# A change to a kernel

A Trainium2 kernel in raw Bass. Each change is traced through the code before it is run; then its result is given, and at the end why.

## The inputs

The reference program's inputs, by name, type and shape:

~~~text
x: float32 [16, 64, 128]
ctx_1024: float32 [16, 1601, 128]
mask_BxS2_bk0: bool [16, 1601]
L0_xattn_Wq: float32 [128, 1024]
L0_xattn_Wkv: float32 [128, 2048]
L0_xattn_Wo: float32 [1024, 128]
L0_xattn_ln1_w: float32 [128]
L0_xattn_ln1_b: float32 [128]
L0_xattn_ln2_w: float32 [128]
L0_xattn_ln2_b: float32 [128]
L0_attn_norm_w: float32 [128]
L0_attn_norm_b: float32 [128]
L0_attn_W_in: float32 [128, 256]
L0_attn_W_gate: float32 [128, 256]
L0_attn_W_dt: float32 [256, 256]
L0_attn_b_dt: float32 [256]
L0_attn_W_B: float32 [256, 16]
L0_attn_W_C: float32 [256, 16]
L0_attn_A_log: float32 [256, 16]
L0_attn_W_out: float32 [256, 128]
L0_ffn_g1: float32 [128]
L0_ffn_g2: float32 [128]
L0_ffn_Wq: float32 [128, 128]
L0_ffn_Wkc: float32 [32, 128]
L0_ffn_Wvc: float32 [32, 128]
L0_ffn_Wo: float32 [128, 128]
L0_ffn_Wr: float32 [8, 128]
L0_ffn_expert_bias: float32 [8]
L0_ffn_sW1: float32 [128, 128]
L0_ffn_sW2: float32 [128, 128]
L0_ffn_sW3: float32 [128, 128]
L0_ffn_eW1: float32 [8, 128, 128]
L0_ffn_eW2: float32 [8, 128, 128]
L0_ffn_eW3: float32 [8, 128, 128]
L1_xattn_g1: float32 [128]
L1_xattn_b1: float32 [128]
L1_xattn_g2: float32 [128]
L1_xattn_b2: float32 [128]
L1_xattn_Wq: float32 [128, 1024]
L1_xattn_Wkv: float32 [128, 2048]
L1_xattn_Wout: float32 [1024, 128]
L1_attn_in_proj_w: float32 [512, 128]
L1_attn_conv_w: float32 [256, 1, 4]
L1_attn_conv_b: float32 [256]
L1_attn_A_log: float32 [4]
L1_attn_dt_w: float32 [4, 256]
L1_attn_dt_b: float32 [4]
L1_attn_B_w: float32 [256, 256]
L1_attn_C_w: float32 [256, 256]
L1_attn_D: float32 [4]
L1_attn_ln_w: float32 [256]
L1_attn_ln_b: float32 [256]
L1_attn_out_proj_w: float32 [128, 256]
L1_ffn_w_gate: float32 [352, 128]
L1_ffn_w_up: float32 [352, 128]
L1_ffn_w_down: float32 [128, 352]
~~~

## The kernel

This version passes the check below. Parts that the changes do not touch are left out, as marked.

~~~python
from contextlib import ExitStack
import numpy as np
import concourse.bass as bass
from concourse import mybir
F32 = mybir.dt.float32
F16 = mybir.dt.float16
BF16 = mybir.dt.bfloat16
U8 = mybir.dt.uint8
U32 = mybir.dt.uint32
I32 = mybir.dt.int32
ALU = mybir.AluOpType
ACT = mybir.ActivationFunctionType
AX = mybir.AxisListType
P = 128
B, L, D = 16, 64, 128
TOK = B * L
NT = TOK // P
PAIRS = B // 2
S = 1601
CT = S // P
TAIL = S - CT * P
KT = CT + 1
H, DH = 16, 64
INNER = H * DH
# ... lines 25 to 30 stand in the diff
LN_EPS = 1e-5
RMS_EPS = 1e-6
class Steps:
    def __init__(self, eng, sem, base=0):
        self.eng, self.sem, self.base, self.n = eng, sem, base, 0
    def mark(self, ins):
        self.n += 1
        return ins.then_inc(self.sem, 1)
    def wait(self):
        self.eng.wait_ge(self.sem, self.base + self.n)
    def link(self, ins):
        self.mark(ins)
        self.wait()
# ... lines 44 to 66 left out
def keep_clock(pe, bank, ident, n):
    for _ in range(n):
        pe.matmul(bank[:, 0:P], ident[:, :], ident[:, :], start=True, stop=True)
def constants(nc, glob, name):
    ident, fold = glob["ident"], glob["fold"]
    made = glob["sem"](f"{name}_made")
    with nc.Block() as block:
        @block.gpsimd
        def _(pool):
            pool.memset(ident[:, :], 0.0).then_inc(made, 1)
            pool.wait_ge(made, 1)
            pool.affine_select(out=ident[:, :], in_=ident[:, :], compare_op=ALU.not_equal, fill=1.0, base=0,
                               pattern=[[-1, P]], channel_multiplier=1).then_inc(made, 1)
            pool.wait_ge(made, 2)
            pool.affine_select(out=fold[:, :], in_=ident[:, :], compare_op=ALU.not_equal, fill=-1.0, base=-(P - 1),
                               pattern=[[0, P]], channel_multiplier=1).then_inc(made, 1)
            pool.wait_ge(made, 3)
def cross_attention(nc, glob, name, ctx_dram, mask_dram, w_dram):
    masked = mask_dram is not None
    ident, fold, xres = glob["ident"], glob["fold"], glob["xres"]
    with ExitStack() as st:
        def sb(n, shape, dt=F32):
            return st.enter_context(nc.sbuf_tensor(f"{name}_{n}", shape, dt))
        def sem(n):
            return glob["sem"](f"{name}_{n}")
        psum = st.enter_context(nc.psum_tensor(f"{name}_psum", [P, 8, 512], F32))
# ... lines 93 to 135 left out
        def context_stats(v, wait, n, par, i, part):
# ... lines 137 to 143 left out
            elif part == 4:
                if not (isinstance(n, int) and n == 0):
                    wait(v, xt_ready, n)
                wait(v, norm_steps, steps.base + steps.n)
                for j in range(KT):
                    steps.mark(v.bn_aggr(xmv[:, j, :], xstats[:, j, :]))
            else:
                steps.wait()
# ... lines 152 to 156 left out
        def context_normal(pool, wait, n, par):
            if not (isinstance(n, int) and n == 0):
                pool.wait_ge(x16_ready, n)
            wait(pool, norm_steps, (n + 1) * NORM_STEPS)
# ... lines 161 to 166 left out
        with ExitStack() as pre:
            def tmp(n, shape, dt=F32):
                return pre.enter_context(nc.sbuf_tensor(f"{name}_{n}", shape, dt))
# ... lines 170 to 174 left out
            stats, mv = tmp("stats", [P, NT, 6]), tmp("mv", [P, NT, 2])
# ... lines 176 to 214 left out
            with nc.Block() as block:
# ... lines 216 to 234 left out
                def _(pe):
# ... lines 236 to 245 left out
                    def turned(n, src):
                        item(n, [(1, src[:, g * P:(g + 1) * P], ident[:, :]) for g in range(8)])
# ... lines 248 to 280 left out
                def _(act):
                    for n in range(N_PREP):
                        if n in by_act:
                            act.wait_ge(prep_ready, n + 1)
                            out, src = copy_of(n, by_act[n])
                            act.activation(out, src, ACT.Copy).then_inc(prep_act, 1)
                        elif n == LATX:
                            act.wait_ge(prep_ready, n + 1)
                            act.activation(latT_hi[:, :], slot_of(n), ACT.Copy).then_inc(latT_hi_ready, 1)
                            act.wait_ge(lnT_ready, 1)
                            act.activation(lnT_hi[:, :], lnT[:, :], ACT.Copy).then_inc(lnT_hi_ready, 1)
                        elif n in halved:
                            act.wait_ge(prep_ready, n + 1)
                            k = halved[n] - 1
                            act.activation(heads_of(qk_hi[k // 2], 8 * (k % 2)), by_heads(n), ACT.Copy).then_inc(qk_hi_ready, 1)
                @block.gpsimd
                def _(pool):
                    if not masked:
                        pool.memset(xt[:, :, D - 1:D], 1.0).then_inc(ones_ready, 1)
                    pool.wait_ge(lat_ready, 2)
                    pool.tensor_copy(lat_hi[:, :, :], latx[:, :, :]).then_inc(lat16_ready, 1)
                    pool.wait_ge(lat16_ready, 1)
                    pool.tensor_tensor(lat_lo[:, :, :], latx[:, :, :], lat_hi[:, :, :], ALU.subtract).then_inc(lat16_ready, 1)
                    if not masked:
                        pool.wait_ge(ones_ready, 1)
                        context_normal(pool, wait_for, 0, 0)
                @block.vector
                def _(v):
# ... lines 309 to 311 left out
                    steps.wait()
# ... lines 313 to 318 left out
                    steps.wait()
# ... lines 320 to 324 left out
                    steps.wait()
                    v.tensor_copy(latx[:, :, 0:D - 1], lat[:, :, 0:D - 1]).then_inc(lat_ready, 1)
                    v.memset(latx[:, :, D - 1:D], 1.0).then_inc(lat_ready, 1)
                    for n in range(N_PREP):
# ... lines 329 to 335 left out
                        elif n == LATX:
                            v.wait_ge(latT_hi_ready, 1)
                            v.tensor_tensor(latT_lo[:, :], slot_of(n), latT_hi[:, :], ALU.subtract).then_inc(latT_lo_ready, 1)
                            v.wait_ge(lnT_hi_ready, 1)
                            v.tensor_tensor(lnT_lo[:, :], lnT[:, :], lnT_hi[:, :], ALU.subtract).then_inc(prep_done, 1)
                        elif n in halved:
                            k = halved[n] - 1
                            v.wait_ge(qk_hi_ready, k + 1)
                            v.tensor_tensor(heads_of(qk_lo[k // 2], 8 * (k % 2)), by_heads(n), heads_of(qk_hi[k // 2], 8 * (k % 2)),
                                            ALU.subtract).then_inc(qk_lo_ready, 1)
                        for b, part in STATS_WITH.get(n, ()):
                            context_stats(v, wait_for, b, b, 0, part)
        attention_loop(nc, glob, name, st, sb, sem, psum, locals(), mask_dram, context_stats, context_normal)
# ... lines 349 to 353 left out
def attention_loop(nc, glob, name, st, sb, sem, psum, held, mask_dram, context_stats, context_normal):
    ident, xres = glob["ident"], glob["xres"]
# ... lines 356 to 359 left out
    NC_ = HL // P
# ... lines 361 to 492 left out
        at, w = a * 1024 + 512 * bank, min(4, KT - 8 * a - 4 * bank) * P
# ... lines 494 to 516 left out
    with nc.Block() as block:
# ... lines 518 to 822 left out
        def _(v):
# ... lines 824 to 828 left out
            def consume(at, item):
# ... lines 830 to 865 left out
                elif kind == "turn":
# ... lines 867 to 870 left out
                    turned = aux[0:NC_, 0:P].unsqueeze(1).to_broadcast([NC_, 2, P])
# ... lines 872 to 932 left out
def selective_scan(nc, glob, w):
    name, ident, xres = "ssm", glob["ident"], glob["xres"]
# ... lines 935 to 939 left out
    with ExitStack() as st:
        def sb(n, shape, dt=F32):
            return st.enter_context(nc.sbuf_tensor(f"{name}_{n}", shape, dt))
        def sem(n):
            return glob["sem"](f"{name}_{n}")
        psum = st.enter_context(nc.psum_tensor(f"{name}_psum", [P, 8, 512], F32))
        slot = [psum[:, 2 * k:2 * k + 2, :].rearrange("p a b -> p (a b)") for k in range(4)]
# ... lines 947 to 950 left out
        stats, mv = sb("stats", [P, NT, 6]), sb("mv", [P, NT, 2])
        roots, rt, rv = (sb(n, [P, 2, NT]) for n in ("roots", "rt", "rv"))
        r1, r2 = roots[:, 0, :], roots[:, 1, :]
        u, xn = sb("u", [P, NT, D]), sb("xn", [P, NT, D])
# ... lines 955 to 964 left out
        steps_v, norm_ready, turned, xnT_ready = (sem(n) for n in ("steps_v", "norm_ready", "turned", "xnT_ready"))
        in_turned, inT_ready, fold_made, fold_ready = (sem(n) for n in ("in_turned", "inT_ready", "fold_made", "fold_ready"))
        dt_made, dt_exp, dt_ln, dt_ready, bc_made, bc_ready = (sem(n) for n in ("dt_made", "dt_exp", "dt_ln", "dt_ready", "bc_made", "bc_ready"))
        z_made, dtz_ready, gate_made, gate_copied, gate_ready = (sem(n) for n in ("z_made", "dtz_ready", "gate_made", "gate_copied", "gate_ready"))
# ... lines 969 to 973 left out
        gated, out_made, res_ready = sem("gated"), sem("out_made"), sem("res_ready")
# ... lines 975 to 992 left out
        with nc.Block() as block:
# ... lines 994 to 1100 left out
            def _(act):
                act.activation(pick[:, :, :], ident[0:2 * N, 0:N].unsqueeze(2).to_broadcast([2 * N, N, P]), ACT.Copy).then_inc(pick_ready, 1)
                act.wait_ge(in_turned, 1)
                act.activation(W_inT[:, :], slot[2][:, 0:DI], ACT.Copy).then_inc(inT_ready, 1)
# ... lines 1105 to 1107 left out
                act.activation(W_fold[:, :], slot[3][:, 0:WIDE], ACT.Copy).then_inc(fold_ready, 1)
                act.wait_ge(vec_in, 48)
                act.wait_ge(turned, 1)
                act.activation(xnT[:, :], slot[0], ACT.Identity, scale=vec[:, 0:1], bias=vec[:, 1:2]).then_inc(xnT_ready, 1)
# ... lines 1112 to 1115 left out
                act.activation(bc[:, :], slot[3][0:2 * N, :], ACT.Copy).then_inc(bc_ready, 1)
# ... lines 1117 to 1121 left out
                def body(o):
                    for k in range(KH):
                        if o.first:
                            act.wait_ge(dt_ready, k + 1)
                        for c in range(HALVES):
                            if not (o.first and k == 0):
                                act.wait_ge(state_ready, o.states(k, c - 1))
                            act.activation(decay[c], dt[k][:, half(c)], ACT.Exp, scale=A[:, k, o.s:o.s + 1]).then_inc(decay_ready, 1)
                    if o.first:
                        for k in range(KH):
                            act.wait_ge(gate_made, k + 1)
                            act.activation(gate[k][:, :], slot[k], ACT.Copy).then_inc(gate_copied, 1)
                states(body)
                for k in range(KH):
                    act.wait_ge(gate_copied, k + 1)
                    act.activation(gate[k][:, :], gate[k][:, :], ACT.Silu).then_inc(gate_ready, 1)
            @block.vector
            def _(v):
# ... lines 1140 to 1177 left out
                v.wait_ge(gate_ready, KH)
# ... lines 1179 to 1184 left out
                for c in range(HALVES):
                    v.wait_ge(out_made, c + 1)
                    steps.mark(v.tensor_tensor(res[:, half(c)], res[:, half(c)], slot[2][:, half(c)], ALU.add))
                steps.wait()
def expert_block(nc, glob, w):
    name, ident, xres = "moe", glob["ident"], glob["xres"]
    NE, TOP, NH, DK = 8, 2, 4, 32
    Q, K4, VR, O, UP, GATED, DOWN = 0, 1, 2, 3, 4, 4 + 1 + NE, 4 + 2 * (1 + NE)
    NW = 4 + 3 * (1 + NE)
    GT = 4
# ... lines 1195 to 1197 left out
    with ExitStack() as st:
        def sb(n, shape, dt=F32):
            return st.enter_context(nc.sbuf_tensor(f"{name}_{n}", shape, dt))
        def sem(n):
            return glob["sem"](f"{name}_{n}")
        psum = st.enter_context(nc.psum_tensor(f"{name}_psum", [P, 8, 512], F32))
        slot = [psum[:, 2 * k:2 * k + 2, :].rearrange("p a b -> p (a b)") for k in range(4)]
        W, WT = sb("W", [P, NW, D]), sb("WT", [P, NW, D])
        vec, bias_r = sb("vec", [P, 2]), sb("bias_r", [P, NE])
        stats, mv = sb("stats", [P, NT, 6]), sb("mv", [P, NT, 2])
        roots, rt, rv = (sb(n, [P, 2, NT]) for n in ("roots", "rt", "rv"))
        r1, r2 = roots[:, 0, :], roots[:, 1, :]
# ... lines 1210 to 1224 left out
        (counted, heads_in, up_in, gated_in, down_in, bias_in, steps_v, norm_ready, turned, wt_made, wt_ready, nxT_ready) = (
            sem(n) for n in ("counted", "heads_in", "up_in", "gated_in", "down_in", "bias_in", "steps_v", "norm_ready", "turned", "wt_made", "wt_ready", "nxT_ready"))
# ... lines 1227 to 1232 left out
        (up_made, gated_made, silu_ready, hid_ready, down_made, added, res_ready) = (
            sem(n) for n in ("up_made", "gated_made", "silu_ready", "hid_ready", "down_made", "added", "res_ready"))
        def scores(g):
            return psum[:, 0:NH, g * GT * L:(g + 1) * GT * L].rearrange("p h (t c) -> p t h c", c=L)
        with nc.Block() as block:
            @block.sync
            def _(sp):
                sp.dma_start(W[:, Q, :], w["Wq"]).then_inc(heads_in, 16)
                for h in range(NH):
                    sp.dma_start(W[DK * h:DK * h + DK, K4, :], w["Wkc"]).then_inc(heads_in, 16)
                sp.dma_start(W[0:DK, VR, :], w["Wvc"]).then_inc(heads_in, 16)
                sp.dma_start(W[DK:WR, VR, :], w["Wr"]).then_inc(heads_in, 16)
                sp.dma_start(W[:, O, :], w["Wo"]).then_inc(heads_in, 16)
                for k, n in enumerate(("g1", "g2")):
                    sp.dma_start(vec[:, k:k + 1], w[n].rearrange("(d o) -> d o", o=1)).then_inc(heads_in, 16)
                for at, s, e, loaded in ((UP, "sW1", "eW1", up_in), (GATED, "sW3", "eW3", gated_in), (DOWN, "sW2", "eW2", down_in)):
                    sp.dma_start(W[:, at, :], w[s]).then_inc(loaded, 16)
                    sp.dma_start(W[:, at + 1:at + 1 + NE, :], w[e].rearrange("e f d -> f e d")).then_inc(loaded, 16)
                sp.dma_start(bias_r[:, :], w["expert_bias"].rearrange("(o e) -> o e", o=1).to_broadcast([P, NE])).then_inc(bias_in, 16)
            HEADS_IN = 16 * (2 + 1 + NH + 3)
            @block.gpsimd
            def _(pool):
                pool.iota(number[:, :], pattern=[[1, NE]], base=0, channel_multiplier=0).then_inc(counted, 1)
                pool.wait_ge(x1_ready, GROUPS)
                pool.tensor_tensor(xres[:, :, :], xres[:, :, :], u[:, :, :], ALU.add).then_inc(res_ready, 1)
            @block.tensor
            def _(pe):
# ... lines 1260 to 1264 left out
                def weights(n, dst):
                    for k, j in enumerate(WT_ITEMS[n]):
                        rows = WR if j == VR else P
                        ins = pe.transpose(dst[:, k * P:k * P + rows], W[0:rows, j, :], ident[0:rows, 0:rows])
                    ins.then_inc(wt_made, 1)
# ... lines 1270 to 1275 left out
                ins.then_inc(turned, 1)
# ... lines 1277 to 1304 left out
                def turn(g):
                    pe.wait_ge(probs_ready, g + 1)
                    for t in range(GT):
                        for k in range(NH // 2):
                            at = (2 * t + k) * P
                            ins = pe.transpose(slot[g][:, at:at + P], probs[g][:, t, 2 * k:2 * k + 2, :].rearrange("p h c -> p (h c)"), ident[:, :])
                    ins.then_inc(pT_made, 1)
# ... lines 1312 to 1363 left out
            def _(act):
                def weights(n, src):
                    items = WT_ITEMS[n]
                    act.wait_ge(wt_made, n + 1)
                    if n == 0:
                        act.activation(WT[:, 0:VR, :].rearrange("p j d -> p (j d)"), src[:, 0:VR * P], ACT.Copy)
                        act.activation(WT[:, VR, 0:WR], src[:, VR * P:VR * P + WR], ACT.Copy)
                        act.activation(WT[:, O, :], src[:, O * P:(O + 1) * P], ACT.Copy).then_inc(wt_ready, 1)
                    else:
                        act.activation(WT[:, items[0]:items[-1] + 1, :].rearrange("p j d -> p (j d)"), src[:, 0:len(items) * P], ACT.Copy).then_inc(wt_ready, 1)
                def exps(g):
                    act.wait_ge(less_ready, g + 1)
                    act.activation(less[g][:, :, :, :], less[g][:, :, :, :], ACT.Exp, scale=float(1.0 / np.sqrt(np.float32(DK)))).then_inc(exp_ready, 1)
                weights(0, slot[0])
                act.wait_ge(turned, 1)
                act.activation(nxT[:, :], slot[1], ACT.Copy, scale=vec[:, 0:1]).then_inc(nxT_ready, 1)
                act.wait_ge(q_made, 1)
                act.activation(qT[:, :], slot[2], ACT.Copy).then_inc(q_ready, 1)
                act.wait_ge(v_made, 1)
                act.activation(vals[:, :, :, :].rearrange("p t b d -> p (t b d)"), slot[2][:, 0:2 * NT * DK], ACT.Copy).then_inc(v_ready, 1)
# ... lines 1384 to 1389 left out
                act.activation(probsT[0][:, :, :, :].rearrange("p t k c -> p (t k c)"), slot[0], ACT.Copy).then_inc(pT_ready, 1)
                for g in range(GROUPS):
                    act.wait_ge(ho_made, g + 1)
                    act.activation(heads_outT[g][:, :], psum[:, 4 + g, :], ACT.Copy).then_inc(ho_ready, 1)
                act.wait_ge(xf_turned, 1)
                act.activation(xfT[:, :], slot[0], ACT.Copy, scale=vec[:, 1:2]).then_inc(xfT_ready, 1)
                for e in range(NE + 1):
# ... lines 1397 to 1401 left out
                    act.wait_ge(up_made, e + 1)
                    if e > 1:
                        act.wait_ge(hid_ready, e - 1)
                    act.activation(act_a[e % 2][:, :], slot[0], ACT.Silu).then_inc(silu_ready, 1)
            @block.vector
            def _(v):
# ... lines 1408 to 1419 left out
                for g in range(GROUPS):
                    steps.link(v.tensor_reduce(mxs[g][:, :, :], scores(g), AX.X, ALU.max))
                    v.tensor_tensor(less[g][:, :, :, :], scores(g), mxs[g][:, :, :].unsqueeze(3).to_broadcast(blocks), ALU.subtract).then_inc(less_ready, 1)
# ... lines 1423 to 1429 left out
                for g in range(GROUPS):
                    v.wait_ge(o_made, g + 1)
                    part = u[:, g * GT:(g + 1) * GT, :].rearrange("p t d -> p (t d)")
                    v.tensor_tensor(part, part, psum[:, 6 + g, :], ALU.add).then_inc(x1_ready, 1)
# ... lines 1434 to 1470 left out
                v.tensor_tensor(lg[:, :, :], lg[:, :, :], col[0][:, :].unsqueeze(2).to_broadcast(wide), ALU.subtract).then_inc(rw_less, 1)
# ... lines 1472 to 1477 left out
                steps.wait()
                for t in range(NT):
                    steps.mark(v.max_index(place[:, t, :], best[:, t, :], rw[:, t, :]))
                v.tensor_tensor(col[0][:, :], best[:, :, 1], best[:, :, 0], ALU.subtract).then_inc(top_less, 1)
                steps.wait()
# ... lines 1483 to 1492 left out
                steps.wait()
# ... lines 1494 to 1501 left out
def three_parts(v, steps, src, parts, rest, high, ready):
    v.wait_ge(high, 1)
    for g in (1, 2):
        r = slice(32 * g, 32 * g + 32)
        steps.mark(v.tensor_tensor(rest[r, :], src[r, :], parts[r, :], ALU.subtract))
    steps.wait()
    for g in (1, 2):
        r = slice(32 * g, 32 * g + 32)
        ins = steps.mark(v.tensor_copy(parts[r, :], rest[r, :]))
    steps.wait()
# ... lines 1512 to 1518 stand in the diff
    IN, OUT, BW, CW = 0, 4, 6, 10
    NW = 14
    DW = NW * P
    PR = NT // 2
    with ExitStack() as st:
        def sb(n, shape, dt=F32):
            return st.enter_context(nc.sbuf_tensor(f"{name}_{n}", shape, dt))
        def sem(n):
            return glob["sem"](f"{name}_{n}")
        psum = st.enter_context(nc.psum_tensor(f"{name}_psum", [P, 8, 512], F32))
        slot = [psum[:, 2 * k:2 * k + 2, :].rearrange("p a b -> p (a b)") for k in range(4)]
# ... lines 1530 to 1533 left out
        until, after, unseen = sb("until", [P, P]), sb("after", [P, P]), sb("unseen", [P, P])
        stats, mv = sb("stats", [P, NT, 6]), sb("mv", [P, NT, 2])
        r1, rt, rv = (sb(n, [P, NT]) for n in ("r1", "rt", "rv"))
        u, uT = sb("u", [P, NT, D]), sb("uT", [P, TOK])
        xc, xs, zs = ([sb(f"{n}{k}", [P, TOK]) for k in range(KH)] for n in ("xc", "xs", "zs"))
        bT, cT = ([sb(f"{n}{k}", [P, TOK]) for k in range(KH)] for n in ("bT", "cT"))
        dt, dneg, dtA = (sb(n, [P, NT, NH]) for n in ("dt", "dneg", "dtA"))
        xtok, xdt, xskip = (sb(n, [P, NT, NH, L]) for n in ("xtok", "xdt", "xskip"))
        seg_lhs = [sb(f"seg_lhs{k}", [P, 8, P]) for k in range(2)]
        decay = [sb(f"decay{k}", [P, 1024]) for k in range(2)]
# ... lines 1544 to 1549 stand in the diff
                             "z_made", "conv_steps", "conv_ready", "xs_ready", "zs_ready", "b_made", "c_made", "bc_ready_a", "bc_ready_v",
                             "dt_made", "dneg_ready", "dt_exp", "dt_ln", "A_exp"))
        (dt_ready, xtok_made, xtok_ready, xdt_ready, skip_ready, seg_ready, seg_made, decay_ready, g_made, mix_ready, y_made, y_ready,
         yn_ready, y_turned, yl_ready, yg_ready, out_made) = (
            sem(n) for n in ("dt_ready", "xtok_made", "xtok_ready", "xdt_ready", "skip_ready", "seg_ready", "seg_made", "decay_ready", "g_made",
                             "mix_ready", "y_made", "y_ready", "yn_ready", "y_turned", "yl_ready", "yg_ready", "out_made"))
# ... lines 1556 to 1559 left out
        with nc.Block() as block:
            @block.sync
            def _(sp):
                sp.dma_start(W[:, IN:IN + 4, :], w["in_proj_w"].rearrange("(k p) d -> p k d", p=P)).then_inc(matrices_in, 16)
                sp.dma_start(W[:, OUT:OUT + 2, :], w["out_proj_w"].rearrange("p (k d) -> p k d", d=P)).then_inc(matrices_in, 16)
                for at, n in ((BW, "B_w"), (CW, "C_w")):
                    for m in range(KH):
                        sp.dma_start(W[:, at + 2 * m:at + 2 * m + 2, :], w[n][m * P:(m + 1) * P, :].rearrange("p (k d) -> p k d", d=P)).then_inc(matrices_in, 16)
                sp.dma_start(dtw[:, :], w["dt_w"]).then_inc(matrices_in, 16)
                sp.dma_start(conv_w[:, :, :], w["conv_w"].rearrange("(k p) o c -> p k (o c)", p=P)).then_inc(vectors_in, 16)
                sp.dma_start(conv_b[:, :], w["conv_b"].rearrange("(k p) -> p k", p=P), allow_slow_non_contiguous=True).then_inc(vectors_in, 16)
                for dst, n in ((ln_w, "ln_w"), (ln_b, "ln_b")):
# ... lines 1572 to 1580 stand in the diff
                steps.mark(pool.affine_select(out=until[:, :], in_=until[:, :], compare_op=ALU.is_ge, fill=0.0, base=0, pattern=[[1, P]], channel_multiplier=-1))
                steps.mark(pool.affine_select(out=after[:, :], in_=after[:, :], compare_op=ALU.is_gt, fill=0.0, base=0, pattern=[[-1, P]], channel_multiplier=1))
                steps.link(pool.affine_select(out=unseen[:, :], in_=unseen[:, :], compare_op=ALU.is_ge, fill=-1e30, base=0, pattern=[[1, P]], channel_multiplier=-1))
                pool.memset(until[0:L, L:P], 0.0)
                pool.memset(unseen[0:L, L:P], -1e30).then_inc(masks_ready, 1)
                pool.wait_ge(xtok_ready, 2)
                pool.wait_ge(vectors_in, VECTORS_IN)
                pool.tensor_tensor(xskip[:, :, :, :],
                                   xtok[:, :, :, :], skip[:, :].unsqueeze(1).unsqueeze(3).to_broadcast([P, NT, NH, L]), ALU.mult).then_inc(skip_ready, 1)
            @block.tensor
            def _(pe):
                keep_clock(pe, slot[3], ident, 24)
# ... lines 1593 to 1604 left out
                ins.then_inc(turned, 1)
# ... lines 1606 to 1613 left out
                pe.wait_ge(uT_ready, 1)
# ... lines 1615 to 1660 left out
                def outputs(n):
# ... lines 1662 to 1666 left out
                    for t in range(2):
                        for h in range(NH):
                            ins = pe.matmul(psum[:, 2 * (n % 2), t * DI + h * L:t * DI + (h + 1) * L], mix[n % 2][:, place(t, h)],
                                            xdt[:, 2 * n + t, h, :], start=True, stop=True)
                    ins.then_inc(y_made, 1)
                pairs(0)
                segments(0)
                for n in range(PR):
                    if n + 1 < PR:
# ... lines 1676 to 1683 stand in the diff
                    ins.then_inc(y_turned, 1)
                keep_clock(pe, slot[1], ident, 10)
                pe.wait_ge(yg_ready, 2)
# ... lines 1687 to 1689 left out
                ins.then_inc(out_made, 1)
            @block.scalar
            def _(act):
# ... lines 1693 to 1695 left out
                act.activation(WT[:, 0:6, :].rearrange("p j d -> p (j d)"), slot[0][:, 0:6 * P], ACT.Copy).then_inc(wt_ready, 1)
                act.activation(dtwT[:, :, :].rearrange("p k h -> p (k h)"), slot[0][:, 6 * P:6 * P + KH * NH], ACT.Copy).then_inc(wt_ready, 1)
                act.wait_ge(turned, 1)
                act.activation(uT[:, :], slot[2], ACT.Copy).then_inc(uT_ready, 1)
                for k in range(KH):
                    act.wait_ge(conv_ready, k + 1)
                    act.activation(xs[k][:, :], xc[k][:, :], ACT.Silu, bias=conv_b[:, k:k + 1]).then_inc(xs_ready, 1)
                for k in range(KH):
                    act.wait_ge(z_made, k + 1)
                    act.activation(zs[k][:, :], slot[1 + k], ACT.Silu).then_inc(zs_ready, 1)
                act.wait_ge(b_made, 1)
                act.activation(bT[0][:, :], slot[3], ACT.Copy).then_inc(bc_ready_a, 1)
                act.wait_ge(c_made, 1)
                act.activation(cT[0][:, :], slot[1], ACT.Copy).then_inc(bc_ready_a, 1)
# ... lines 1710 to 1713 left out
                for g in range(2):
                    act.wait_ge(xtok_made, g + 1)
                    act.activation(xtok[:, 4 * g:4 * g + 4, :, :].rearrange("p t h c -> p (t h c)"), slot[g], ACT.Copy).then_inc(xtok_ready, 1)
                for n in range(PR):
                    act.wait_ge(seg_made, n + 1)
# ... lines 1719 to 1724 stand in the diff
            @block.vector
            def _(v):
                steps = Steps(v, steps_v)
                normal_stats(v, steps, xres, stats, mv)
                var = mv[:, :, 1:2].rearrange("p t o -> p (t o)")
                steps.link(v.tensor_scalar(rv[:, :], var, LN_EPS, None, ALU.add))
                rsqrt(v, steps, r1[:, :], rv[:, :], rt[:, :])
                for t in range(NT):
                    ins = v.tensor_scalar(u[:, t, :], xres[:, t, :], mv[:, t, 0:1], r1[:, t:t + 1], ALU.subtract, ALU.mult)
# ... lines 1734 to 1737 left out
                for k in range(KH):
# ... lines 1739 to 1741 left out
                    steps.link(v.tensor_scalar(dst, src, conv_w[:, k, DC - 1:DC], None, ALU.mult))
                    for s in range(1, DC):
                        ins = v.scalar_tensor_tensor(dst[:, :, s:L], src[:, :, 0:L - s], conv_w[:, k, DC - 1 - s:DC - s], dst[:, :, s:L], ALU.mult, ALU.add)
# ... lines 1745 to 1750 stand in the diff
                v.tensor_copy(cT[1][:, :], slot[2]).then_inc(bc_ready_v, 1)
                v.wait_ge(dt_made, 1)
                wide = [P, NT, NH]
# ... lines 1754 to 1803 left out
                v.wait_ge(out_made, 1)
                res = xres[:, :, :].rearrange("p t d -> p (t d)")
                steps.link(v.tensor_tensor(res, res, slot[0], ALU.add))
def quantize(v, steps, x, big, xn, scale, rinv):
    shape = list(x.shape)
    steps.link(v.tensor_reduce(scale, x, AX.X, ALU.max, apply_absolute_value=True))
    steps.link(v.tensor_scalar(scale, scale, 1.0 / 6.0, 1e-12, ALU.mult, ALU.max))
    steps.link(v.reciprocal(rinv, scale))
    steps.link(v.tensor_scalar(rinv, rinv, 1.0 - 2.0 ** -23, None, ALU.mult))
    steps.link(v.tensor_tensor(xn, x, rinv.unsqueeze(2).to_broadcast(shape), ALU.mult))
    steps.link(v.tensor_scalar(big.bitcast(I32), xn.bitcast(I32), 0x7F800000, None, ALU.bitwise_and))
    steps.link(v.tensor_scalar(big, big, 1.0, 0.5 * 1.5 * 2.0 ** 23, ALU.max, ALU.mult))
# ... lines 1816 to 1832 stand in the diff
        def sem(n):
# ... lines 1834 to 1909 stand in the diff
                    if t:
                        product(t - 1)
# ... lines 1912 to 1936 stand in the diff
                def fp4(x):
                    blocks = x.shape[1]
                    return quantize(v, steps, x, *(s[:, 0:blocks, :] for s in (big, xn)), *(s[:, 0:blocks] for s in (scale, rinv)))
# ... lines 1940 to 1960 stand in the diff
def perceiver(nc, ins, out):
    with ExitStack() as ctx:
        taken = []
        glob = {"sem": lambda n: taken.append(nc.alloc_semaphore(n)) or taken[-1]}
        for n, shape in (("ident", [P, P]), ("fold", [P, P]), ("xres", [P, NT, D])):
            glob[n] = ctx.enter_context(nc.sbuf_tensor(n, shape, F32))
        xres = glob["xres"]
        glob["bc_dram"] = nc.dram_tensor("ssm_bc_rows", (32, TOK), F32, kind="Internal").ap()
        glob["kept_rows"] = nc.dram_tensor("context_rows", (B, P, 2, KT, D), F16, kind="Internal").ap()
        glob["kept_cols"] = nc.dram_tensor("context_cols", (B, P, 2, KT * P), F16, kind="Internal").ap()
        x_in, x_out = glob["sem"]("x_in"), glob["sem"]("x_out")
        def weights(prefix):
            return {n[len(prefix):]: a for n, a in ins.items() if n.startswith(prefix)}
# ... lines 1974 to 1977 left out
        with nc.Block() as block:
            @block.sync
            def _(sp):
                sp.dma_start(xres[:, :, :], ins["x"].rearrange("b l d -> (b l) d").rearrange("(t p) d -> p t d", p=P)).then_inc(x_in, 16)
                sp.wait_ge(x_in, 16)
        constants(nc, glob, "const")
        end_stage()
        w = weights("L0_xattn_")
        cross_attention(nc, glob, "x0", ins["ctx_1024"], None,
                        {"Wq": w["Wq"], "Wkv": w["Wkv"], "Wo": w["Wo"], "w1": w["ln1_w"], "b1": w["ln1_b"], "w2": w["ln2_w"], "b2": w["ln2_b"]})
        end_stage()
        selective_scan(nc, glob, weights("L0_attn_"))
        end_stage()
        expert_block(nc, glob, weights("L0_ffn_"))
        end_stage()
        w = weights("L1_xattn_")
# ... lines 1994 to 2002 stand in the diff
            def _(sp):
                sp.dma_start(out.rearrange("b l d -> (b l) d").rearrange("(t p) d -> p t d", p=P), xres[:, :, :]).then_inc(x_out, 16)
                sp.wait_ge(x_out, 16)
def kernel(**inputs):
# ... lines 2007 to 2009 left out
    arrays, ins = {}, {}
    for name, a in inputs.items():
        a = np.ascontiguousarray(a)
        arrays[f"in_{name}"] = a
        ins[name] = nc.dram_tensor(f"in_{name}", a.shape, mybir.dt.from_np(a.dtype), kind="ExternalInput").ap()
# ... lines 2015 to 2018 left out
~~~

## The check

Each version is built for the chip and then run in the instruction-level simulator with its race detector on. The run must end, and the outputs must be finite and agree with the reference within bounds. A version can fail by a data race, a semaphore race, a deadlock, NaN or inf, wrong values, a read of memory that it has not written, or a refusal by the build. The simulator fills memory that was never written with NaN and refuses most reads of bytes that still belong to an earlier tile.

## Change 1, to the kernel above

~~~diff
--- before.py
+++ after.py
@@ -25,6 +25,10 @@
 HL = H * L
 HALF = HL // 2
 STEPS = 2 * (KT + 1)
+FI, FBLOCK = 352, 16
+FT = -(-FI // P)
+FREST = FI - (FT - 1) * P
+FWIDTH = [P] * (FT - 1) + [FREST]
 BIG = 3.0e38
 SCORE_UNIT = 4.0
 Q_UNIT = DH ** -0.5 / SCORE_UNIT
@@ -1512,7 +1516,7 @@
     r = slice(64, 96)
     steps.link(v.tensor_tensor(rest[r, :], rest[r, :], parts[r, :], ALU.subtract))
     v.tensor_copy(parts[r, :], rest[r, :]).then_inc(ready, 1)
-def state_space_block(nc, glob, w):
+def state_space_block(nc, glob, w, w_next):
     name, ident, xres = "ssd", glob["ident"], glob["xres"]
     DI, NH, DC = 256, 4, 4
     KH = DI // P
@@ -1544,6 +1548,15 @@
         mix = [sb(f"mix{k}", [P, 1024]) for k in range(2)]
         yt, yn = sb("yt", [P, NT, DI]), sb("yn", [P, NT, DI])
         yl, yg = ([sb(f"{n}{k}", [P, TOK]) for k in range(KH)] for n in ("yl", "yg"))
+        DOWN = 2 * FT * D
+        WB = (DOWN + FI) // FBLOCK
+        Wall = sb("Wall", [P, DOWN + FI])
+        q_big, q_xn = sb("q_big", [P, WB, FBLOCK]), sb("q_xn", [P, WB, FBLOCK])
+        q_scale, q_rinv = sb("q_scale", [P, WB]), sb("q_rinv", [P, WB])
+        gateT, upT, downT = glob["gateT"], glob["upT"], glob["downT"]
+        next_in, zeroed, wq_ready, wq_turned = (sem(n) for n in ("next_in", "zeroed", "wq_ready", "wq_turned"))
+        wq_out = sem("wq_out")
+        turned_at = (psum[:, 1, :], psum[:, 3, :], psum[:, 5, :])
         (matrices_in, vectors_in, steps_v, steps_p, masks_ready, norm_ready, wt_made, wt_ready, turned, uT_ready, x_made, z_made, conv_steps,
          conv_ready, xs_ready, zs_ready, b_made, c_made, bc_ready_a, bc_ready_v, dt_made, dneg_ready, dt_exp, dt_ln, A_exp) = (
             sem(n) for n in ("matrices_in", "vectors_in", "steps_v", "steps_p", "masks_ready", "norm_ready", "wt_made", "wt_ready", "turned", "uT_ready", "x_made",
@@ -1572,9 +1585,19 @@
                     sp.dma_start(dst[:, :], w[n].rearrange("(k p) -> p k", p=P), allow_slow_non_contiguous=True).then_inc(vectors_in, 16)
                 for dst, n in ((dt_b, "dt_b"), (A, "A_log"), (skip, "D")):
                     sp.dma_start(dst[:, :], w[n].rearrange("(o h) -> o h", o=1).to_broadcast([P, NH])).then_inc(vectors_in, 16)
+                for k, n in enumerate(("w_gate", "w_up")):
+                    at = k * FT * D
+                    sp.dma_start(Wall[:, at:at + (FT - 1) * D].rearrange("p (t d) -> p t d", d=D),
+                                 w_next[n][0:(FT - 1) * P, :].rearrange("(t p) d -> p t d", p=P)).then_inc(next_in, 16)
+                    sp.dma_start(Wall[0:FREST, at + (FT - 1) * D:at + FT * D], w_next[n][(FT - 1) * P:FI, :]).then_inc(next_in, 16)
+                sp.dma_start(Wall[:, DOWN:DOWN + FI], w_next["w_down"]).then_inc(next_in, 16)
             @block.gpsimd
             def _(pool):
                 steps = Steps(pool, steps_p)
+                for k in range(2):
+                    ins = pool.memset(Wall[FREST:P, ((k + 1) * FT - 1) * D:(k + 1) * FT * D], 0.0)
+                ins.then_inc(zeroed, 1)
+                pool.wait_ge(zeroed, 1)
                 steps.mark(pool.memset(until[:, :], 1.0))
                 steps.mark(pool.memset(after[:, :], 1.0))
                 steps.link(pool.memset(unseen[:, :], 0.0))
@@ -1676,8 +1699,18 @@
                         segments(n + 1)
                         pairs(n + 1)
                     outputs(n)
-                keep_clock(pe, slot[2], ident, 36)
+                pe.wait_ge(wq_ready, 1)
+                for k in range(2):
+                    for t in range(FT):
+                        at = (k * FT + t) * D
+                        ins = pe.transpose(turned_at[k][:, t * P:t * P + FWIDTH[t]], Wall[0:FWIDTH[t], at:at + D], ident[0:FWIDTH[t], 0:FWIDTH[t]])
+                    ins.then_inc(wq_turned, 1)
+                for t in range(FT):
+                    ins = pe.transpose(turned_at[2][0:FWIDTH[t], t * P:(t + 1) * P], Wall[:, DOWN + t * P:DOWN + t * P + FWIDTH[t]], ident[:, :])
+                ins.then_inc(wq_turned, 1)
+                keep_clock(pe, slot[3], ident, 26)
                 pe.wait_ge(yn_ready, 1)
+                pe.wait_ge(wq_out, 1)
                 for k in range(KH):
                     for t in range(NT):
                         ins = pe.transpose(slot[2 + k][:, t * P:(t + 1) * P], yn[:, t, k * P:(k + 1) * P], ident[:, :])
@@ -1719,6 +1752,12 @@
                     if n > 1:
                         act.wait_ge(mix_ready, n - 1)
                     act.activation(decay[n % 2][:, :], slot[2], ACT.Exp).then_inc(decay_ready, 1)
+                act.wait_ge(wq_turned, 3)
+                act.activation(gateT[:, :], turned_at[0][:, 0:FI], ACT.Copy)
+                act.activation(upT[:, :], turned_at[1][:, 0:FI], ACT.Copy)
+                for t in range(FT):
+                    ins = act.activation(downT[0:FWIDTH[t], t, :], turned_at[2][0:FWIDTH[t], t * P:(t + 1) * P], ACT.Copy)
+                ins.then_inc(wq_out, 1)
                 for k in range(KH):
                     act.wait_ge(y_turned, k + 1)
                     act.activation(yl[k][:, :], slot[2 + k], ACT.Identity, scale=ln_w[:, k:k + 1], bias=ln_b[:, k:k + 1]).then_inc(yl_ready, 1)
@@ -1745,6 +1784,9 @@
                         if s < DC - 1:
                             steps.link(ins)
                     ins.then_inc(conv_ready, 1)
+                v.wait_ge(next_in, 16 * 5)
+                v.wait_ge(zeroed, 1)
+                quantize(v, steps, Wall[:, :].rearrange("p (b k) -> p b k", k=FBLOCK), q_big[:, :, :], q_xn[:, :, :], q_scale[:, :], q_rinv[:, :]).then_inc(wq_ready, 1)
                 v.wait_ge(b_made, 2)
                 v.tensor_copy(bT[1][:, :], slot[0]).then_inc(bc_ready_v, 1)
                 v.wait_ge(c_made, 2)
@@ -1816,17 +1858,14 @@
     steps.link(v.tensor_tensor(xn, xn, big, ALU.add))
     steps.link(v.tensor_tensor(xn, xn, big, ALU.subtract))
     return v.tensor_tensor(x, xn, scale.unsqueeze(2).to_broadcast(shape), ALU.mult)
-def fp4_block(nc, glob, w):
+def fp4_block(nc, glob):
     name, ident, xres = "fp4", glob["ident"], glob["xres"]
-    I, BLOCK = 352, 16
-    IT = -(-I // P)
-    REST = I - (IT - 1) * P
-    width = [P] * (IT - 1) + [REST]
+    gateT, upT, downT = glob["gateT"], glob["upT"], glob["downT"]
     GROUPS = 4
     GT = NT // GROUPS
-    WB = (2 * IT * D + I) // BLOCK
-    HB = GT * I // BLOCK
-    DOWN = 2 * IT * D
+    UG = 2
+    UT = NT // UG
+    HB = max(GT * FI, UT * D) // FBLOCK
     with ExitStack() as st:
         def sb(n, shape, dt=F32):
             return st.enter_context(nc.sbuf_tensor(f"{name}_{n}", shape, dt))
@@ -1834,76 +1873,53 @@
             return glob["sem"](f"{name}_{n}")
         psum = st.enter_context(nc.psum_tensor(f"{name}_psum", [P, 8, 512], F32))
         slot = [psum[:, 2 * k:2 * k + 2, :].rearrange("p a b -> p (a b)") for k in range(4)]
-        Wall = sb("Wall", [P, DOWN + I])
-        gateT, upT, downT = sb("gateT", [P, I]), sb("upT", [P, I]), sb("downT", [P, IT, D])
-        u, uT = sb("u", [P, NT, D]), sb("uT", [P, TOK])
+        u, uT = sb("u", [P, NT, D]), [sb(f"uT{g}", [P, UT * P]) for g in range(UG)]
         stats, mv = sb("stats", [P, NT, 6]), sb("mv", [P, NT, 2])
         r1, rt, rv = (sb(n, [P, NT]) for n in ("r1", "rt", "rv"))
-        big, xn = sb("big", [P, max(WB, HB), BLOCK]), sb("xn", [P, max(WB, HB), BLOCK])
-        scale, rinv = sb("scale", [P, max(WB, HB)]), sb("rinv", [P, max(WB, HB)])
-        act_gate = [sb(f"act_gate{k}", [P, I]) for k in range(2)]
-        h, hT = sb("h", [P, NT, I]), [sb(f"hT{k}", [P, IT, P]) for k in range(2)]
-        (weights_in, steps_v, zeroed, wq_ready, w_turned, w_out, u_ready, u_turned, uT_ready, gate_made, up_made, gate_ready,
-         h_ready, hq_ready, h_turned, hT_ready, out_made) = (
-            sem(n) for n in ("weights_in", "steps_v", "zeroed", "wq_ready", "w_turned", "w_out", "u_ready", "u_turned", "uT_ready",
-                             "gate_made", "up_made", "gate_ready", "h_ready", "hq_ready", "h_turned", "hT_ready", "out_made"))
-        WEIGHTS_IN = 16 * 5
+        big, xn = sb("big", [P, HB, FBLOCK]), sb("xn", [P, HB, FBLOCK])
+        scale, rinv = sb("scale", [P, HB]), sb("rinv", [P, HB])
+        act_gate = [sb(f"act_gate{k}", [P, FI]) for k in range(2)]
+        h, hT = sb("h", [P, NT, FI]), [sb(f"hT{k}", [P, FT, P]) for k in range(2)]
+        (steps_v, u_ready, u_turned, uT_ready, gate_made, up_made, gate_ready, h_ready, hq_ready, h_turned, hT_ready, out_made) = (
+            sem(n) for n in ("steps_v", "u_ready", "u_turned", "uT_ready", "gate_made", "up_made", "gate_ready", "h_ready", "hq_ready",
+                             "h_turned", "hT_ready", "out_made"))
         with nc.Block() as block:
-            @block.sync
-            def _(sp):
-                for k, n in enumerate(("w_gate", "w_up")):
-                    at = k * IT * D
-                    sp.dma_start(Wall[:, at:at + (IT - 1) * D].rearrange("p (t d) -> p t d", d=D),
-                                 w[n][0:(IT - 1) * P, :].rearrange("(t p) d -> p t d", p=P)).then_inc(weights_in, 16)
-                    sp.dma_start(Wall[0:REST, at + (IT - 1) * D:at + IT * D], w[n][(IT - 1) * P:I, :]).then_inc(weights_in, 16)
-                sp.dma_start(Wall[:, DOWN:DOWN + I], w["w_down"]).then_inc(weights_in, 16)
-            @block.gpsimd
-            def _(pool):
-                for k in range(2):
-                    ins = pool.memset(Wall[REST:P, ((k + 1) * IT - 1) * D:(k + 1) * IT * D], 0.0)
-                ins.then_inc(zeroed, 1)
             @block.tensor
             def _(pe):
-                keep_clock(pe, slot[3], ident, 60)
-                pe.wait_ge(u_ready, 1)
-                for t in range(NT):
-                    ins = pe.transpose(slot[2][:, t * P:(t + 1) * P], u[:, t, :], ident[:, :])
-                ins.then_inc(u_turned, 1)
-                keep_clock(pe, slot[3], ident, 30)
-                pe.wait_ge(wq_ready, 1)
-                for k in range(2):
-                    for t in range(IT):
-                        at = (k * IT + t) * D
-                        ins = pe.transpose(psum[:, k, t * P:t * P + width[t]], Wall[0:width[t], at:at + D], ident[0:width[t], 0:width[t]])
-                    ins.then_inc(w_turned, 1)
-                for t in range(IT):
-                    ins = pe.transpose(psum[0:width[t], 2, t * P:(t + 1) * P], Wall[:, DOWN + t * P:DOWN + t * P + width[t]], ident[:, :])
-                ins.then_inc(w_turned, 1)
-                keep_clock(pe, slot[3], ident, 4)
-                pe.wait_ge(w_out, 2)
-                pe.wait_ge(uT_ready, 1)
+                def turn(g):
+                    pe.wait_ge(u_ready, g + 1)
+                    for t in range(UT):
+                        ins = pe.transpose(psum[:, 4 + g, t * P:(t + 1) * P], u[:, g * UT + t, :], ident[:, :])
+                    ins.then_inc(u_turned, 1)
                 def up(t):
+                    if t % UT == 0:
+                        pe.wait_ge(uT_ready, t // UT + 1)
                     if t > 1:
                         pe.wait_ge(h_ready, t - 1)
-                    left = uT[:, t * P:(t + 1) * P]
-                    pe.matmul(psum[:, 2 * (t % 2), 0:I], left, gateT[:, :], start=True, stop=True).then_inc(gate_made, 1)
-                    pe.matmul(psum[:, 2 * (t % 2) + 1, 0:I], left, upT[:, :], start=True, stop=True).then_inc(up_made, 1)
+                    left = uT[t // UT][:, t % UT * P:(t % UT + 1) * P]
+                    pe.matmul(psum[:, 2 * (t % 2), 0:FI], left, gateT[:, :], start=True, stop=True).then_inc(gate_made, 1)
+                    pe.matmul(psum[:, 2 * (t % 2) + 1, 0:FI], left, upT[:, :], start=True, stop=True).then_inc(up_made, 1)
                 def down(t):
                     if t % GT == 0:
                         pe.wait_ge(hq_ready, t // GT + 1)
                     if t > 1:
                         pe.wait_ge(hT_ready, t - 1)
-                    for k in range(IT):
-                        ins = pe.transpose(psum[0:width[k], 4 + t % 2, k * P:(k + 1) * P], h[:, t, k * P:k * P + width[k]], ident[:, :])
+                    for k in range(FT):
+                        ins = pe.transpose(psum[0:FWIDTH[k], 4 + t % 2, k * P:(k + 1) * P], h[:, t, k * P:k * P + FWIDTH[k]], ident[:, :])
                     ins.then_inc(h_turned, 1)
                 def product(t):
                     pe.wait_ge(hT_ready, t + 1)
-                    for k in range(IT):
-                        ins = pe.matmul(slot[3][:, t * P:(t + 1) * P], hT[t % 2][0:width[k], k, :], downT[0:width[k], k, :],
-                                        start=k == 0, stop=k == IT - 1)
+                    for k in range(FT):
+                        ins = pe.matmul(slot[3][:, t * P:(t + 1) * P], hT[t % 2][0:FWIDTH[k], k, :], downT[0:FWIDTH[k], k, :],
+                                        start=k == 0, stop=k == FT - 1)
                     ins.then_inc(out_made, 1)
-                pe.wait_ge(w_out, 3)
-                for t in range(NT):
+                keep_clock(pe, slot[3], ident, 34)
+                turn(0)
+                keep_clock(pe, slot[3], ident, 3)
+                up(0)
+                up(1)
+                turn(1)
+                for t in range(2, NT):
                     up(t)
                 for t in range(NT):
                     down(t)
@@ -1912,25 +1928,23 @@
                 product(NT - 1)
             @block.scalar
             def _(act):
-                act.wait_ge(u_turned, 1)
-                act.activation(uT[:, :], slot[2], ACT.Copy).then_inc(uT_ready, 1)
-                act.wait_ge(w_turned, 3)
-                act.activation(gateT[:, :], psum[:, 0, 0:I], ACT.Copy).then_inc(w_out, 1)
-                act.activation(upT[:, :], psum[:, 1, 0:I], ACT.Copy).then_inc(w_out, 1)
-                for t in range(IT):
-                    ins = act.activation(downT[0:width[t], t, :], psum[0:width[t], 2, t * P:(t + 1) * P], ACT.Copy)
-                ins.then_inc(w_out, 1)
+                def turned(g):
+                    act.wait_ge(u_turned, g + 1)
+                    act.activation(uT[g][:, :], psum[:, 4 + g, :], ACT.Copy).then_inc(uT_ready, 1)
+                turned(0)
                 for t in range(NT):
+                    if t == 2:
+                        turned(1)
                     act.wait_ge(gate_made, t + 1)
                     if t > 1:
                         act.wait_ge(h_ready, t - 1)
-                    act.activation(act_gate[t % 2][:, :], psum[:, 2 * (t % 2), 0:I], ACT.Silu).then_inc(gate_ready, 1)
+                    act.activation(act_gate[t % 2][:, :], psum[:, 2 * (t % 2), 0:FI], ACT.Silu).then_inc(gate_ready, 1)
                 for t in range(NT):
                     act.wait_ge(h_turned, t + 1)
                     if t > 1:
                         act.wait_ge(out_made, t - 1)
-                    act.activation(hT[t % 2][:, 0:IT - 1, :].rearrange("p k t -> p (k t)"), psum[:, 4 + t % 2, 0:(IT - 1) * P], ACT.Copy)
-                    act.activation(hT[t % 2][0:REST, IT - 1, :], psum[0:REST, 4 + t % 2, (IT - 1) * P:IT * P], ACT.Copy).then_inc(hT_ready, 1)
+                    act.activation(hT[t % 2][:, 0:FT - 1, :].rearrange("p k t -> p (k t)"), psum[:, 4 + t % 2, 0:(FT - 1) * P], ACT.Copy)
+                    act.activation(hT[t % 2][0:FREST, FT - 1, :], psum[0:FREST, 4 + t % 2, (FT - 1) * P:FT * P], ACT.Copy).then_inc(hT_ready, 1)
             @block.vector
             def _(v):
                 steps = Steps(v, steps_v)
@@ -1940,21 +1954,19 @@
                 normal_stats(v, steps, xres, stats, mv)
                 steps.link(v.tensor_scalar(rv[:, :], mv[:, :, 1:2].rearrange("p t o -> p (t o)"), LN_EPS, None, ALU.add))
                 rsqrt(v, steps, r1[:, :], rv[:, :], rt[:, :])
-                for t in range(NT):
-                    steps.mark(v.tensor_scalar(u[:, t, :], xres[:, t, :], mv[:, t, 0:1], r1[:, t:t + 1], ALU.subtract, ALU.mult))
-                steps.wait()
-                fp4(u[:, :, :].rearrange("p t (b k) -> p (t b) k", k=BLOCK)).then_inc(u_ready, 1)
-                v.wait_ge(u_ready, 1)
-                v.wait_ge(weights_in, WEIGHTS_IN)
-                v.wait_ge(zeroed, 1)
-                fp4(Wall[:, :].rearrange("p (b k) -> p b k", k=BLOCK)).then_inc(wq_ready, 1)
+                for g in range(UG):
+                    for t in range(g * UT, (g + 1) * UT):
+                        steps.mark(v.tensor_scalar(u[:, t, :], xres[:, t, :], mv[:, t, 0:1], r1[:, t:t + 1], ALU.subtract, ALU.mult))
+                    steps.wait()
+                    fp4(u[:, g * UT:(g + 1) * UT, :].rearrange("p t (b k) -> p (t b) k", k=FBLOCK)).then_inc(u_ready, 1)
+                v.wait_ge(u_ready, UG)
                 for t in range(NT):
                     v.wait_ge(gate_ready, t + 1)
                     v.wait_ge(up_made, t + 1)
-                    v.tensor_tensor(h[:, t, :], act_gate[t % 2][:, :], psum[:, 2 * (t % 2) + 1, 0:I], ALU.mult).then_inc(h_ready, 1)
+                    v.tensor_tensor(h[:, t, :], act_gate[t % 2][:, :], psum[:, 2 * (t % 2) + 1, 0:FI], ALU.mult).then_inc(h_ready, 1)
                     if t % GT == GT - 1:
                         v.wait_ge(h_ready, t + 1)
-                        fp4(h[:, t - GT + 1:t + 1, :].rearrange("p t (b k) -> p (t b) k", k=BLOCK)).then_inc(hq_ready, 1)
+                        fp4(h[:, t - GT + 1:t + 1, :].rearrange("p t (b k) -> p (t b) k", k=FBLOCK)).then_inc(hq_ready, 1)
                 v.wait_ge(out_made, NT)
                 res = xres[:, :, :].rearrange("p t d -> p (t d)")
                 steps.link(v.tensor_tensor(res, res, slot[3], ALU.add))
@@ -1994,9 +2006,11 @@
         cross_attention(nc, glob, "x1", ins["ctx_1024"], ins["mask_BxS2_bk0"],
                         {"Wq": w["Wq"], "Wkv": w["Wkv"], "Wo": w["Wout"], "w1": w["g1"], "b1": w["b1"], "w2": w["g2"], "b2": w["b2"]})
         end_stage()
-        state_space_block(nc, glob, weights("L1_attn_"))
+        for n, shape in (("gateT", [P, FI]), ("upT", [P, FI]), ("downT", [P, FT, D])):
+            glob[n] = ctx.enter_context(nc.sbuf_tensor(f"fp_{n}", shape, F32))
+        state_space_block(nc, glob, weights("L1_attn_"), weights("L1_ffn_"))
         end_stage()
-        fp4_block(nc, glob, weights("L1_ffn_"))
+        fp4_block(nc, glob)
         end_stage()
         with nc.Block() as block:
             @block.sync
~~~

### Trace

1. Hunks in order.
 - Module constants: FI=352, FBLOCK=16, FT=3, FREST=96, FWIDTH=[128,128,96].
 - `state_space_block` takes `w_next`.
 - New SBUF: `Wall` [128,1120], `q_big`/`q_xn` [128,70,16], `q_scale`/`q_rinv` [128,70]. New semaphores: `next_in`, `zeroed`, `wq_ready`, `wq_turned`, `wq_out`. `turned_at` is PSUM banks 1, 3, 5.
 - Sync: five DMAs into `Wall`. Pool: two memsets of `Wall`, then a wait.
 - PE: nine transposes; `keep_clock` moves from slot[2] to slot[3]; a wait on `wq_out`.
 - ACT: five copies into `gateT`, `upT`, `downT`. Vector: one `quantize` after the convolutions.
 - `fp4_block`: weight work removed, `u` handled in two groups, `uT` split in two, PSUM banks 4 and 5 used for turning `u`.
 - `perceiver`: three outer tensors and the new calls.

2. Filling `Wall`. DOWN=768 and DOWN+FI=1120, so WB=70. For k=0 the DMAs write columns 0:256 on all rows and 256:384 on rows 0:96. For k=1 they write 384:640 and 640:768 on rows 0:96. The last writes 768:1120. The memsets take rows 96:128 of columns `(k+1)*FT-1` times 128, which are 256:384 and 640:768. Does any byte stay unwritten or get two writers? The regions are disjoint and cover all 1120 columns.

3. Are the waits exact? Five DMAs of 16 give 80, and `v.wait_ge(next_in, 16 * 5)` takes only the full sum, so a mixture of partial completions cannot satisfy it. `zeroed` rises only on the second memset. Both memsets use partitions 96 to 127, so each Q7 core involved does its share of the first before the second; the increment follows completion on all cores. Vector also waits `zeroed`.

4. `quantize` on `Wall`. The view is [128,70,16], `q_big` and `q_xn` match it, and the scales broadcast from [128,70]. Every internal op is a `steps.link`; the returned multiply is unmarked and gets `.then_inc(wq_ready, 1)`. The all-zero blocks get scale 1e-12 from the `ALU.max`, so no reciprocal of zero. The `steps` name at this point may be rebound in lines 1739 to 1741, which are left out; the printed `steps.link` calls around it show a usable Vector counter.

5. PE transposes in the SSD block. Gate and up: for t=0, 1, 2 the outputs are columns 0:128, 128:256, 256:352 on 128 partitions, with identity sizes 128, 128, 96. Down: inputs of width 128, 128, 96 give rows 0:128, 0:128, 0:96 and columns up to 384. Each fits one bank. `wq_turned` rises once for k=0, once for k=1, once after down, so 3. ACT waits for 3.

6. May another engine still use banks 1, 3, 5? The `outputs` lines write `psum[:, 2 * (n % 2), t * DI + h * L ...]`: n=0 bank 0, n=1 bank 2, n=2 bank 0, n=3 bank 2, columns up to 512. So pending y reads concern banks 0 and 2. Bank 5 belongs to slot[2], last read by `act.activation(decay[n % 2][:, :], slot[2], ACT.Exp)` for n=3. The last outputs use `mix[1]`, which needs that decay. The opening wait of `outputs` (lines 1662 to 1666) is left out, but a read of `mix` there must follow its readiness. Banks 1 and 3 were read by ACT's `xtok` copies from slot[0] and slot[1], ahead of the decays on ACT's strict FIFO. The exact bank of `pairs` is left out; whichever it is, its reader produces `mix` before `outputs(3)`.

7. Does the moved `keep_clock(pe, slot[3], ident, 26)` hit live data? It writes bank 6, columns 0:128. The last consumer of a product there would be the making of `mix` for n=3, again before `outputs(3)`. It runs while ACT reads 1, 3, 5 and Vector reads 0 or 2: different banks, so the collision rule of the Trainium skill's PSUM page is not touched.

8. Reuse afterwards. The yn transposes write slot[2] and slot[3], banks 4 to 7, while ACT may be reading bank 5. `pe.wait_ge(wq_out, 1)` stands before them, and `wq_out` is on the last of five ACT copies. Since ACT is strict FIFO, gate and up copies are finished too. The later slot[1] clock matmuls (bank 2) and the final product in slot[0] (banks 0, 1) come after the same wait.

9. Cycle in the SSD block? Vector waits on DMA and Pool's first instructions, neither of which waits on Vector. PE then waits `wq_ready`, already on its way since Vector quantizes before `b_made`. ACT waits `wq_turned`, PE waits `wq_out`, then ACT waits `y_turned`. The chain is one-directional.

10. Space. Added per partition: 3 × 4480 + 2 × 280 + 1408 + 1408 + 1536 = 18352 bytes. The printed SSD tensors come to roughly 130 KiB and the globals 5 KiB; the hidden `W` and `WT` of 14 blocks add 14 KiB. About 167 KiB stands well below the 208 KiB usable. The outer tensors are entered before SSD's own stack, so they outlive it.

11. Handover. `gateT`, `upT` and `downT` are first read in `fp4_block`. Writers are the ACT copies, whose completion PE has seen through `wq_out` before the SSD block ends. Row range: `downT[0:FWIDTH[k], k, :]` reads only rows 0:96 at k=2, exactly those written.

12. `fp4_block` groups. UT=4, so `u` gives 4 × 8=32 blocks; `h` gives 2 × 22=44; HB=max(704,512)/16=44. Sixteen-wide blocks stay within a token, so splitting changes no value. Group 0's final multiply reads `xn` and `scale` unwaited; can group 1's `tensor_reduce` overwrite `scale` early? Between them stand four `tensor_scalar` ops and `steps.wait()`. VectorE's queue is strict FIFO, so completion of those four puts the earlier reads behind. `v.wait_ge(u_ready, UG)` closes the same point before `h`.

13. `fp4_block` order. PE: turn(0) to bank 4, up(0), up(1), turn(1) to bank 5, up(2) onward. ACT: uT[0], silu 0, silu 1, uT[1], silu 2. up(0) needs `uT_ready` 1; up(2) needs `h_ready` 1, which needs u group 1 and silu 0; up(4) needs `uT_ready` 2; up(7) needs `h_ready` 6. ACT's `u_turned` 2 precedes up(2) on PE and needs only `u_ready` 2. No cycle. Mid-trip check: up(4) reads `uT[1]` columns 0:128; up(7) reads 384:512.

14. Bank reuse in `fp4_block`: `down(t)` writes banks 4 and 5 after all ups, hence after `uT_ready` 2, so ACT's reads are finished. up writes banks 0 to 3 with `h_ready` t-1 guarding both the silu and multiply reads. Clock matmuls in bank 6 precede `product`, whose first matmul has `start=True`. Removed waits on `weights_in`, `w_turned` and `w_out` guarded only work that moved.

15. Weighing: no fault was found. The riskiest new access is the PE write to banks 1, 3, 5 and ACT's read of them beside the y work; the write is placed behind `outputs(3)`, and the reuse is closed by `pe.wait_ge(wq_out, 1)`. Remaining doubt lies in the left-out `pairs`, `outputs` and y-reading lines. The forecast is a pass.

Verdict before the run: it passes the check (chance of passing: 90 in 100).

### Result

The version passed the check. It also gave the right result on a Trainium2 chip.

## Why change 1 passed

A near version failed with a data race:

~~~text
RaceCondition: Serialization hazard (Pool instruction with Q7 core 0 writing SBUF partitions 96-111 then Pool instruction with Q7 core 6 writing SBUF partitions 96-111): the earlier instruction is Pool instruction #577 and engine Pool is only synchronized with Pool instructions through #575 when the current instruction issues; two Q7 cores both reading, or both writing, the same 16 SBUF partitions at the same time can corrupt data and hang the Pool engine (seen on trn2 hardware). Make the Pool engine wait for the earlier instruction's completion before it issues the current one.
Earlier instruction:
[cut]
~~~

From that version to this one:

~~~diff
--- before.py
+++ after.py
@@ -1598,4 +1598,5 @@
                     ins = pool.memset(Wall[FREST:P, ((k + 1) * FT - 1) * D:(k + 1) * FT * D], 0.0)
                 ins.then_inc(zeroed, 1)
+                pool.wait_ge(zeroed, 1)
                 steps.mark(pool.memset(until[:, :], 1.0))
                 steps.mark(pool.memset(after[:, :], 1.0))
~~~

The easiest place to break is the Pool hand-off in the diff's fourth hunk. The two memsets `Wall[FREST:P, ...]` start at partition 96. Q7 cores are counted from the operand's start partition (a settled fact), so core 0 writes 96-111 and core 1 writes 112-127. The next Pool instruction, `pool.memset(until[:, :], 1.0)`, starts at partition 0, so there 96-111 belongs to core 6. Program order does not hold core 6 back until core 0 finishes; the Trainium skill's GPSIMD page says consecutive Pool instructions are no barrier between cores.

`pool.wait_ge(zeroed, 1)` keeps it right: `zeroed` rises only when the second memset completes on all its cores, and each core does its share of the first memset before that.

The near version lacks only that line. Its message reports core 0, then core 6, writing 96-111, with Pool synchronized only through #575 when #577 is the earlier instruction. The later instruction is cut off; #577 is likely the second `Wall` memset and the other likely the `until` memset. The tiles differ, so this is no overlap of bytes. The deciding rule, that two cores must not write the same 16 partitions at once, comes from the message. `v.wait_ge(zeroed, 1)` orders only Vector and could not help Pool.

The trace in hindsight. Step 3 came closest: it found both memsets on partitions 96 to 127 and so on the same cores, but it tested only that pair and Vector's wait. It never compared the start at 96 with the start at 0 of the following `until` memset, and step 1 merely listed "then a wait". Step 15 therefore placed the main risk in PSUM banks 1, 3 and 5 and passed over the line the near version shows to be necessary. Steps 6 and 7 rested partly on the left-out `pairs` and `outputs` lines, and step 4 on a `steps` name in left-out lines; the simulator's pass settles those doubts for the simulator, and the chip run gave the right result.

To carry over. When a Pool instruction with a non-zero start partition is added beside Pool work on other start partitions, map each Q7 core from each operand's own start, and check for a completion wait wherever different cores get the same 16 partitions, even if the tiles differ.
